# A change to a kernel

A Trainium2 kernel in raw Bass. Each change is traced through the code before it is run; then its result is given, and at the end why.

## The inputs

From the reference program:

~~~python
kernel_name = 'mk_vit_tower_cls_d2_tok_img768_r4_66144b'
~~~

The reference program's inputs, by name, type and shape:

~~~text
x: float32 [32, 3, 64, 64]
cls_tok: float32 [1, 1, 192]
L0_tok_W: float32 [192, 768]
L0_tok_b: float32 [192]
L0_attn_w_qkv: float32 [192, 576]
L0_attn_b_qkv: float32 [576]
L0_attn_w_l: float32 [12, 12]
L0_attn_b_l: float32 [12]
L0_attn_w_w: float32 [12, 12]
L0_attn_b_w: float32 [12]
L0_attn_w_proj: float32 [192, 192]
L0_attn_b_proj: float32 [192]
L0_ffn_norm_scale: float32 [192]
L0_ffn_gate_w: float32 [16, 192]
L0_ffn_gate_b: float32 [16]
L0_ffn_mlp1_w: float32 [16, 768, 192]
L0_ffn_mlp1_b: float32 [16, 768]
L0_ffn_mlp2_w: float32 [16, 192, 384]
L0_ffn_mlp2_b: float32 [16, 192]
L1_attn_Wb: float32 [192, 192]
L1_attn_bb: float32 [192]
L1_attn_Wd: float32 [192, 1]
L1_attn_bd: float32 [1]
L1_attn_Wi: float32 [192, 192]
L1_attn_bi: float32 [192]
L1_attn_gamma: float32 [192]
L1_attn_beta: float32 [192]
L1_ffn_router_w: float32 [192, 8]
L1_ffn_wi: float32 [8, 192, 768]
L1_ffn_wo: float32 [8, 768, 192]
~~~

## The kernel

This version passes the check below. Parts that the changes do not touch are left out, as marked.

~~~python
from contextlib import ExitStack
import concourse.bass as bass
from concourse import mybir
F32 = mybir.dt.float32
F32R = mybir.dt.float32r
ALU = mybir.AluOpType
ACT = mybir.ActivationFunctionType
AX_X = mybir.AxisListType.X
IMAGES, PATCHES, DIM = 32, 16, 192
SEQ = PATCHES + 1
TOKENS = IMAGES * SEQ
IMG_TILE = 7
TILE = IMG_TILE * SEQ
NTILES = -(-IMAGES // IMG_TILE)
TILE_IMGS = [min(IMG_TILE, IMAGES - IMG_TILE * i) for i in range(NTILES)]
ROWS = [n * SEQ for n in TILE_IMGS]
HALF = TOKENS // 2
KA, KB = 128, DIM - 128
PIX = 768
PIXC = PIX // 128
HEADS, HDIM = 12, 16
HG = HEADS // 2
HROWS = HG * SEQ
HD = HG * HDIM
# ... lines 25 to 29 left out
NBLK = DIM // 3
LIMIT = 7.0
EPS = 1e-5
# ... lines 33 to 36 left out
def layout(blocks):
    at, out = 0, {}
# ... lines 39 to 45 left out
PK2, PK2_COLS = layout([
    ("scale", DIM), ("gate_a", E0), ("gate_b", E0), ("gb", E0), ("b1", E0 * 6),
    ("wall_a", 7 * NBLK), ("wall_b", 7 * NBLK), ("ball", 7), ("gamma", DIM), ("beta", DIM),
    ("sel", NBLK), ("rout_a", E1), ("rout_b", E1)])
RW, RW_COLS = layout([
    ("ones", 128), ("bv", DIM), ("bw", HEADS * SEQ), ("b2", DIM)])
def build(nc, xp, tokw, rows, pk1, pk2, w0, w1, out):
    ctx = ExitStack()
    with ctx:
        def sb(name, shape, dt=F32, stack=ctx):
            return stack.enter_context(nc.sbuf_tensor(name, shape, dt))
        def sem(name):
            return ctx.enter_context(nc.semaphore(name))
        pk2_sb = sb("pk2_sb", [128, PK2_COLS])
        rows_sb = sb("rows_sb", [16, RW_COLS])
        ident = sb("ident", [128, 128])
        h = sb("h", [128, NTILES, DIM])
        xn = sb("xn", [128, NTILES, DIM])
        xw = sb("xw", [128, NTILES, DIM])
        xt = sb("xt", [128, 2, TOKENS])
        stats = sb("stats", [128, NTILES, 6])
# ... lines 67 to 73 stand in the diff
        grec = sb("grec", [128, NTILES])
        gexp = sb("gexp", [128, NTILES, E0])
        top8 = sb("top8", [128, NTILES, 8])
        above = sb("above", [128, NTILES, E0])
# ... lines 78 to 83 left out
        eps_col, half_pi_col = eps_t[:, 0:1], hpi_t[:, 0:1]
# ... lines 85 to 95 left out
        pk1_sb = sb("pk1_sb", [128, PK1_COLS], stack=early)
# ... lines 97 to 108 left out
        wmix = sb("wmix", [128, 2, HG * 2, SEQ], stack=early)
# ... lines 110 to 113 left out
        bvec = sb("bvec", [128, 3, HALF], stack=scan)
# ... lines 115 to 121 left out
        dec = sb("dec", [128, HALF], stack=scan)
# ... lines 123 to 129 left out
        rmat = sb("rmat", [128, SEQ, 3, 4, IMAGES // 2], stack=scan)
# ... lines 131 to 142 left out
        ps = ctx.enter_context(nc.psum_tensor("ps", [128, 8, 512], F32))
# ... lines 144 to 146 left out
        def p2(name, r=128):
            a, n = PK2[name]
            return pk2_sb[0:r, a:a + n]
# ... lines 150 to 154 left out
        tokw_in, rows_in, pk1_in, pk2_in, ident_in = (sem(n) for n in ("tokw_in", "rows_in", "pk1_in", "pk2_in", "ident_in"))
        xp_in = [sem(f"xp_in{i}") for i in range(NTILES)]
        cleared = sem("cleared")
        tok_mm, h0_ready = sem("tok_mm"), sem("h0_ready")
        ln = [dict(step=sem(f"ln{k}_step"), mean=sem(f"ln{k}_mean"), sd=sem(f"ln{k}_sd"),
                   xn=sem(f"ln{k}_xn")) for k in range(5)]
        tr = [dict(mm=sem(f"tr{k}_mm"), act=sem(f"tr{k}_act"), dve=sem(f"tr{k}_dve")) for k in range(5)]
        qk_mm, q_ready, k_ready, v_mm, v_ready = (sem(n) for n in ("qk_mm", "q_ready", "k_ready", "v_mm", "v_ready"))
# ... lines 163 to 166 left out
        wmix_ready, mix_mm, abd_ready, proj_mm, h1_ready = (
            sem(n) for n in ("wmix_ready", "mix_mm", "abd_ready", "proj_mm", "h1_ready"))
        ssq_ready, rms_sd, rms_rs, t_ready = (sem(n) for n in ("ssq_ready", "rms_sd", "rms_rs", "t_ready"))
# ... lines 170 to 174 left out
        b1_ready, hx_ready, hb_ready, bw_in = (sem(n) for n in ("b1_ready", "hx_ready", "hb_ready", "bw_in"))
# ... lines 176 to 180 left out
        wall_mm, bvec_ready, dec_ready, inj_ready = (sem(n) for n in ("wall_mm", "bvec_ready", "dec_ready", "inj_ready"))
        nsq_ready, norm_ready, ang_ready, sin_ready, rot_step, wq_ready = (
            sem(n) for n in ("nsq_ready", "norm_ready", "ang_ready", "sin_ready", "rot_step", "wq_ready"))
        scan_step = [sem(f"scan_step{k}") for k in range(2)]
        base2_ready, hz_act, hz_dve, ht_mm, ht_ready, h3_ready = (
            sem(n) for n in ("base2_ready", "hz_act", "hz_dve", "ht_mm", "ht_ready", "h3_ready"))
        stored = sem("stored")
# ... lines 188 to 193 stand in the diff
            dict(E=E1, C=C1, W2=W2C1, dram=w1, s=moe[1]),
        ]
        def periods(eng, n_experts, period):
            period(0, 0, 0, 0, True, True)
# ... lines 198 to 204 left out
        block = ctx.enter_context(nc.Block())
        @block.sync
        def _(sp):
            sp.dma_start(tokw_sb[:], tokw.rearrange("p (c d) -> p c d", d=DIM)).then_inc(tokw_in, 16)
# ... lines 209 to 216 stand in the diff
            def load2(layer, dram, e, k):
                n = layer["W2"]
                sp.dma_start(raw2[k][:, 0:n], dram[bass.ds(e, 1), :, 2 * W1C:2 * W1C + n].rearrange("a p c -> (a p) c"))\
                  .then_inc(layer["s"]["raw2"][k], 16)
            for n, layer in enumerate(LAYERS):
                s = layer["s"]
                for k in range(2):
                    if n:
                        sp.wait_ge(LAYERS[0]["s"]["w1_hi"], 2 * (E0 - 1 + k))
                        sp.wait_ge(LAYERS[0]["s"]["w1_lo"], 2 * (E0 - 1 + k))
                    load1(layer, layer["dram"], k, k)
                    if n:
                        sp.wait_ge(LAYERS[0]["s"]["w2_hi"], E0 - 1 + k)
                        sp.wait_ge(LAYERS[0]["s"]["w2_lo"], E0 - 1 + k)
                    load2(layer, layer["dram"], k, k)
                with sp.Fori(0, layer["E"] // 2 - 1) as i:
                    for k in range(2):
                        sp.wait_ge(s["w1_hi"], 4 * i + 2 * k + 2)
                        sp.wait_ge(s["w1_lo"], 4 * i + 2 * k + 2)
                        load1(layer, layer["dram"], 2 * i + 2 + k, k)
                        sp.wait_ge(s["w2_hi"], 2 * i + k + 1)
                        sp.wait_ge(s["w2_lo"], 2 * i + k + 1)
                        load2(layer, layer["dram"], 2 * i + 2 + k, k)
            for i in range(NTILES):
                sp.wait_ge(moe[1]["y"], NTILES * (E1 - 1) + i + 1)
                sp.dma_start(out[tile_cols(i), :], h[0:ROWS[i], i, :]).then_inc(stored, 16)
            sp.wait_ge(stored, 16 * NTILES)
# ... lines 244 to 256 stand in the diff
                act.activation(xt[:, 0, 0:4 * TILE].rearrange("p (t c) -> p t c", t=4),
                               ps[:, b0, :].rearrange("p (t c) -> p t c", t=4)[:, :, 0:TILE], ACT.Copy)\
                   .then_inc(tr[k]["act"], 1)
                act.activation(xt[:, 0, 4 * TILE:TOKENS], ps[:, b0 + 2, 0:ROWS[4]], ACT.Copy).then_inc(tr[k]["act"], 1)
                act.activation(xt[0:n, 1, 4 * TILE:TOKENS], ps[0:n, b0 + 2, 128:128 + ROWS[4]], ACT.Copy)\
                   .then_inc(tr[k]["act"], 1)
            def split_x(k, t):
                act.wait_ge(tr[t]["act"], 3)
                act.wait_ge(tr[t]["dve"], 1)
                act.activation(xa_hi[:], xt[:, 0, :], ACT.Copy).then_inc(xhi[k], 1)
                act.activation(xb_hi[:], xt[:, 1, :], ACT.Copy).then_inc(xhi[k], 1)
                act.activation(xb_hl[0:64, :], xt[0:64, 1, :], ACT.Copy).then_inc(xhi[k], 1)
            def split_w1(layer, e, k, pair, reused):
                s = layer["s"]
                act.wait_ge(s["raw1"][k], 16 * pair + 16)
                if reused:
                    act.wait_ge(s["up"], 6 * e - 6)
                for a in (0, W1C):
                    act.activation(w1_hi[k][:, a:a + W1C], raw1[k][:, a:a + W1C], ACT.Copy).then_inc(s["w1_hi"], 1)
# ... lines 276 to 283 left out
            act.wait_ge(pk1_in, 16)
            for c in range(2):
                act.wait_ge(qk_mm, 2 * c + 2)
                act.activation(k_sb[0:HD, c, :].rearrange("p (a b) -> p a b", a=2), ps[0:HD, 4 * c + 2:4 * c + 4, 0:HALF],
                               ACT.Identity, bias=p1("bqk")[0:HD, 2 + c:3 + c]).then_inc(k_ready, 1)
# ... lines 289 to 296 left out
            def mixed_out(n):
                act.wait_ge(lg_mm, n + 1)
                at = QUARTERS[n]
                act.activation(lg[0:HROWS, at, :], ps[0:HROWS, 4 + at, 0:HALF], ACT.Identity,
                               bias=p1("bl")[0:HROWS, at // 2:at // 2 + 1]).then_inc(lg_ready, 1)
            def exp_scores(n):
                act.wait_ge(lg_shift, n + 1)
                act.activation(prob[0:HROWS, QUARTERS[n], :], lg[0:HROWS, QUARTERS[n], :], ACT.Exp).then_inc(exp_ready, 1)
# ... lines 305 to 312 left out
            mixed_out(2)
            mixed_out(3)
            exp_scores(2)
            exp_scores(3)
# ... lines 317 to 325 stand in the diff
                act.wait_ge(rt[k]["shift"], 1)
                act.activation(gexp[:, :, 0:E], gexp[:, :, 0:E], ACT.Exp).then_inc(rt[k]["exp"], 1)
            def period0(p, k, pair, age, has_up, has_next):
                layer, s = LAYERS[0], moe[0]
                def linear(j):
# ... lines 331 to 334 left out
                    act.activation(lin[:, j, :].rearrange("p (a b) -> p a b", a=2), ps[:, slot:slot + 2, 0:HALF],
                                   ACT.Identity, bias=b1x[:, bass.ds(6 * p + 3 + j, 1)]).then_inc(s["lin"], 1)
# ... lines 337 to 355 left out
                if has_next:
                    split_w1(layer, p + 2, k, pair + 1, True)
                if not has_up:
# ... lines 359 to 361 left out
                    act.activation(comb_t[:, 4, 0:ROWS[4]], ps[0:E0, 4, 0:ROWS[4]], ACT.Copy).then_inc(ct_ready, 1)
                if has_up:
                    split_w2(layer, p, k, pair, age > 1)
                    high(2, p, k)
            exps(0, E0)
# ... lines 367 to 391 stand in the diff
            for c in range(3):
                act.activation(hz[0:64, c, 0:HALF].rearrange(halves, t=SEQ),
                               hs[0:64, :, c, :].rearrange("p t b -> p b t"), ACT.Copy).then_inc(hz_act, 1)
            for i, r in enumerate(ROWS):
                act.wait_ge(ht_mm, i + 1)
                act.activation(xw[0:r, i, :].rearrange("p (b c) -> p c b", c=3),
                               ps[0:r, i, 0:DIM].rearrange("p (c b) -> p c b", c=3), ACT.Copy).then_inc(ht_ready, 1)
            root(3)
            root(4)
            evac_transposed(4, 5, 128)
            split_x(1, 4)
            def period1(p, k, pair, age, has_up, has_next):
                layer, s = LAYERS[1], moe[1]
# ... lines 405 to 413 left out
                if has_next:
                    split_w1(layer, p + 2, k, pair + 1, True)
# ... lines 416 to 418 left out
        @block.gpsimd
        def _(pool):
            pool.memset(eps_t[:], EPS).then_inc(cleared, 1)
# ... lines 422 to 428 stand in the diff
                s = layer["s"]
                if reused:
                    pool.wait_ge(s["up"], 6 * e - 6)
                for n, a in enumerate((0, W1C)):
                    pool.wait_ge(s["w1_hi"], 2 * e + n + 1)
                    pool.tensor_tensor(w1_lo[k][:, a:a + W1C], raw1[k][:, a:a + W1C], w1_hi[k][:, a:a + W1C].bitcast(F32),
                                       ALU.subtract).then_inc(s["w1_lo"], 1)
            def low_w2(layer, e, k, pair, reused):
# ... lines 437 to 440 left out
                pool.tensor_tensor(w2_lo[k][:, 0:n], raw2[k][:, 0:n], w2_hi[k][:, 0:n].bitcast(F32), ALU.subtract)\
                    .then_inc(s["w2_lo"], 1)
            def make_period(layer):
                def period(p, k, pair, age, has_up, has_next):
                    if has_next:
                        low_w1(layer, p + 2, k, pair + 1, True)
# ... lines 447 to 449 left out
            pool.wait_ge(pk1_in, 16)
            pool.wait_ge(ln[0]["xn"], NTILES)
            for i, r in enumerate(ROWS):
                pool.tensor_tensor(h[0:r, i, :], h[0:r, i, :], p1("bp", r), ALU.add).then_inc(hb_ready, 1)
            low_w1(LAYERS[0], 0, 0, 0, False)
            low_w1(LAYERS[0], 1, 1, 0, False)
            pool.wait_ge(ln[1]["xn"], NTILES)
# ... lines 457 to 464 stand in the diff
            for i, r in enumerate(ROWS):
                pool.tensor_tensor(h[0:r, i, :], h[0:r, i, :], xn[0:r, i, :], ALU.add).then_inc(hx_ready, 1)
                pool.wait_ge(hx_ready, NTILES + 2 + i)
                pool.tensor_tensor(h[0:r, i, :], h[0:r, i, :], p2("beta", r), ALU.add).then_inc(base2_ready, 1)
            pool.wait_ge(rot_step, DQ_STEP)
# ... lines 470 to 475 stand in the diff
            def row_stats(k, src, ready):
                s = ln[k]
                for i, r in enumerate(ROWS):
                    ready(i)
                    dve.bn_stats(stats[0:r, i, :], src[0:r, i, :]).then_inc(s["step"], 1)
                for i, r in enumerate(ROWS):
                    dve.wait_ge(s["step"], i + 1)
                    dve.bn_aggr(mv[0:r, i, :], stats[0:r, i, :]).then_inc(s["mean"], 1)
            def layer_norm(k, src, ready):
                s = ln[k]
                row_stats(k, src, ready)
# ... lines 487 to 496 stand in the diff
            def evac_transposed(k, b0, n=KB):
                dve.wait_ge(tr[k]["mm"], NTILES)
                dve.tensor_copy(xt[0:n, 1, 0:4 * TILE].rearrange("p (t c) -> p t c", t=4),
                                ps[0:n, b0 + 1, :].rearrange("p (t c) -> p t c", t=4)[:, :, 0:TILE]).then_inc(tr[k]["dve"], 1)
            def split_x(k):
                dve.wait_ge(xhi[k], 1)
                dve.tensor_tensor(xa_lo[:], xt[:, 0, :], xa_hi[:].bitcast(F32), ALU.subtract).then_inc(xlo[k], 1)
                dve.wait_ge(xhi[k], 2)
                dve.tensor_tensor(xb_hl[64:128, :], xt[64:128, 1, :], xb_hi[64:128, :].bitcast(F32), ALU.subtract)\
                   .then_inc(xlo[k], 1)
            def router(k, E, top, on_probs):
                s, n = rt[k], [0]
                def step(ins):
                    n[0] += 1
                    ins.then_inc(s["step"], 1)
# ... lines 512 to 521 left out
                def logits():
                    dve.wait_ge(s["mm"], NTILES)
                    bank = ps[:, 6, 0:NTILES * E].rearrange("p (t e) -> p t e", e=E)
                    for tiles, m in ((slice(0, 4), TILE), (slice(4, 5), ROWS[4])):
                        n[0] += 1
                        if k == 0:
                            dve.tensor_tensor(gl[0:m, tiles, 0:E], bank[0:m, tiles, :], p2("gb", m).unsqueeze(1)
                                              .to_broadcast([m, tiles.stop - tiles.start, E]), ALU.add).then_inc(s["step"], 1)
                        else:
                            dve.tensor_copy(gl[0:m, tiles, 0:E], bank[0:m, tiles, :]).then_inc(s["step"], 1)
                    dve.wait_ge(s["step"], n[0])
                    step(dve.tensor_reduce(gmax[:], g, AX_X, ALU.max))
                    dve.tensor_tensor(x, g, each(gmax[:]), ALU.subtract).then_inc(s["shift"], 1)
# ... lines 535 to 548 left out
                def places(d0, d1):
                    d = d0
                    while d < d1:
# ... lines 552 to 555 left out
                        step(dve.tensor_tensor(b[:, :, d:E], a[:, :, d:E], a[:, :, 0:E - d], ALU.add))
                        d *= 2
                def weights():
                    place = same[(E.bit_length() - 1) % 2][:, :, 0:E]
                    step(dve.tensor_tensor(place, place, each(count[:]), ALU.add))
                    step(dve.scalar_tensor_tensor(place, place, float(top), equal[:, :, 0:E], ALU.is_le, ALU.mult))
                    step(dve.tensor_tensor(place, place, above[:, :, 0:E], ALU.add))
                    if not on_probs:
                        dve.wait_ge(s["exp"], 1)
                    last = dve.tensor_tensor(c, place, x, ALU.mult)
                    if not on_probs:
                        step(last)
                        normalize(c)
                        last = dve.tensor_tensor(c, c, each(grec[:]), ALU.mult)
# ... lines 570 to 580 stand in the diff
                dve.wait_ge(qk_mm, 2 * c + 1)
                dve.tensor_scalar(q_sb[0:HD, c, :].rearrange("p (a b) -> p a b", a=2), ps[0:HD, 4 * c:4 * c + 2, 0:HALF],
                                  p1("bqk")[0:HD, c:c + 1], HDIM ** -0.5, ALU.add, ALU.mult).then_inc(q_ready, 1)
            for c in range(2):
                dve.wait_ge(q_ready, c + 1)
                for g in range(HG):
                    dve.tensor_scalar(qd[0:HD, c, :, g * SEQ:(g + 1) * SEQ], q_sb[0:HD, c, :].rearrange("p (b n) -> p b n", n=SEQ),
                                      p1("head")[0:HD, g:g + 1], None, ALU.mult).then_inc(qd_ready, 1)
            delta = p1("delta", HROWS).unsqueeze(1).to_broadcast([HROWS, 2 * HEADS, SEQ])
            for mix, name, ready in ((lmix, "wl", lmix_ready), (wmix, "ww", wmix_ready)):
                dve.tensor_tensor(mix[0:HROWS].rearrange("p a g n -> p (a g) n"),
                                  p1(name, HROWS).unsqueeze(2).to_broadcast([HROWS, 2 * HEADS, SEQ]), delta, ALU.mult)\
                   .then_inc(ready, 1)
            by_image = [HROWS, IMAGES // 2, SEQ]
            def shift(n):
                at = QUARTERS[n]
                x = lg[0:HROWS, at, :].rearrange("p (b m) -> p b m", m=SEQ)
                dve.wait_ge(lg_ready, n + 1)
                dve.tensor_reduce(smax[0:HROWS, at, :], x, AX_X, ALU.max).then_inc(smax_ready, 1)
# ... lines 600 to 602 left out
            def normalize_probs(n):
                at = QUARTERS[n]
                y = prob[0:HROWS, at, :].rearrange("p (b m) -> p b m", m=SEQ)
                dve.wait_ge(exp_ready, n + 1)
                dve.tensor_reduce(ssum[0:HROWS, at, :], y, AX_X, ALU.add).then_inc(ssum_ready, 1)
                dve.wait_ge(ssum_ready, n + 1)
                dve.reciprocal(srec[0:HROWS, at, :], ssum[0:HROWS, at, :]).then_inc(srec_ready, 1)
# ... lines 610 to 620 left out
            for i, r in enumerate(ROWS):
# ... lines 622 to 625 left out
                by = [r, HEADS, ni, SEQ]
                dve.tensor_tensor(abd[i % 2][0:r, :, 0:r].rearrange("p g (b n) -> p g b n", n=SEQ),
                                  ps[0:r, 4 + i % 2, 0:HEADS * SEQ].rearrange("p (g n) -> p g n", n=SEQ).unsqueeze(2)
                                  .to_broadcast(by),
# ... lines 630 to 647 stand in the diff
            dve.tensor_copy(b1v[:, :, 0:C0], p2b[:, :, 0:C0]).then_inc(b1_ready, 1)
            dve.tensor_scalar(b1v[:, :, C0:6], p2b[:, :, C0:6], 1.0, None, ALU.add).then_inc(b1_ready, 1)
            evac_transposed(2, 0, 128)
            split_x(0)
            def add_expert(s, p, k, i, age):
                r = ROWS[i]
# ... lines 654 to 656 left out
                dve.scalar_tensor_tensor(h[0:r, i, :], ps[0:r, DOWN_BANKS[i], 0:DIM], comb[0:r, i, bass.ds(p - 1, 1)],
                                         h[0:r, i, :], ALU.mult, ALU.add).then_inc(s["y"], 1)
            def bias_rows():
                dve.wait_ge(moe[0]["y"], NTILES * (E0 - 1))
                for i, r in enumerate(ROWS):
                    dve.wait_ge(b2_mm, i + 1)
                    dve.tensor_tensor(h[0:r, i, :], ps[0:r, BIAS_BANKS[i], 0:DIM], h[0:r, i, :], ALU.add)\
# ... lines 664 to 666 left out
            def period0(p, k, pair, age, has_up, has_next):
                s = moe[0]
                def gate(j):
# ... lines 670 to 673 left out
                    dve.tensor_scalar(glu[:, j, :].rearrange("p (a b) -> p a b", a=2), ps[:, slot:slot + 2, 0:HALF],
                                      b1x[:, bass.ds(6 * p + j, 1)], LIMIT, ALU.add, ALU.min).then_inc(s["glu"], 1)
# ... lines 676 to 679 left out
                def value(j):
# ... lines 681 to 684 left out
                    dve.tensor_tensor(aval[:, j, :], gact[:, j, :], lin[:, j, :], ALU.mult).then_inc(s["aval"], 1)
# ... lines 686 to 691 left out
                def add(i):
# ... lines 693 to 720 left out
                add(2)
                if has_up:
                    value(2)
                add(3)
                add(4)
# ... lines 726 to 729 left out
            layer_norm(2, h, lambda i: dve.wait_ge(moe[0]["y"], NTILES * (E0 - 1) + i + 1))
            evac_transposed(3, 5)
            n = [0]
            def part(ins):
                n[0] += 1
                ins.then_inc(rot_step, 1)
            def step(ins):
# ... lines 737 to 743 stand in the diff
            dve.wait_ge(norm_ready, 1)
            step(dve.tensor_scalar(norm[:], norm[:], 1e-8, None, ALU.max))
            part(dve.tensor_scalar(turns[:], norm[:], 0.25 / PI, MAGIC, ALU.mult, ALU.add))
            step(dve.tensor_scalar(half_ang[:], norm[:], 0.5, None, ALU.mult))
            step(dve.tensor_scalar(turns[:], turns[:], MAGIC, None, ALU.subtract))
            step(dve.scalar_tensor_tensor(half_ang[:], turns[:], -TWO_PI_HI, half_ang[:], ALU.mult, ALU.add))
            step(dve.scalar_tensor_tensor(half_ang[:], turns[:], -TWO_PI_LO, half_ang[:], ALU.mult, ALU.add))
            dve.tensor_scalar(half_ang[:], half_ang[:], 3.1415925, -3.1415925, ALU.min, ALU.max).then_inc(ang_ready, 1)
            dve.wait_ge(ang_ready, 1)
            dve.scalar_tensor_tensor(habs[:], half_ang[:], -1.0, half_ang[:], ALU.mult, ALU.max).then_inc(ang_ready, 1)
            step(dve.reciprocal(rnorm[:], norm[:]))
            part(dve.tensor_tensor(bun[:, 0, :], bvec[:, 2, :], rnorm[:], ALU.mult))
# ... lines 756 to 762 stand in the diff
            step(dve.scalar_tensor_tensor(dq[:], qv[:], 2.0, d2, ALU.mult, ALU.mult))
            assert n[0] == DQ_STEP
            part(dve.tensor_tensor(qq[:], dq[:], qv[:], ALU.mult))
            part(dve.tensor_tensor(qx[:, 0:2, :], dq[:, 0:2, :], qv[:, 1:3, :], ALU.mult))
            part(dve.tensor_tensor(qx[:, 2, :], dq[:, 0, :], qv[:, 2, :], ALU.mult))
            dve.wait_ge(rot_step, DQ_STEP + 1)
            step(dve.tensor_tensor(bsq[:], d2, qq[:], ALU.subtract))
            def entry(o, c):
                return rmat[:, :, o, c, :].rearrange("p t b -> p b t")
            def by_image(ap):
                return ap.rearrange("p (b t) -> p b t", t=SEQ)
            for o, (a, b) in enumerate(((1, 2), (2, 0), (0, 1))):
                part(dve.tensor_tensor(entry(o, o), by_image(bsq[:, a, :]), by_image(qq[:, b, :]), ALU.subtract))
            dve.wait_ge(wq_ready, 1)
# ... lines 777 to 783 stand in the diff
                for chain in range(2):
                    im = slice(chain * QI, (chain + 1) * QI)
                    if t > 1:
                        dve.wait_ge(scan_step[chain], 2 * t - 2)
                    dve.tensor_tensor(prod[:, :, :, im], rmat[:, t, :, :, im], hs[:, t - 1, :, im].unsqueeze(1)
                                      .to_broadcast([128, 3, 4, QI]), ALU.mult).then_inc(scan_step[chain], 1)
                for chain in range(2):
                    im = slice(chain * QI, (chain + 1) * QI)
                    dve.wait_ge(scan_step[chain], 2 * t - 1)
                    dve.tensor_reduce(hs[:, t, 0:3, im], prod[:, :, :, im].rearrange("p o c b -> p o b c"), AX_X, ALU.add)\
                       .then_inc(scan_step[chain], 1)
            for chain in range(2):
                dve.wait_ge(scan_step[chain], 2 * SEQ - 2)
# ... lines 797 to 800 left out
            row_stats(3, xw, lambda i: dve.wait_ge(ht_ready, i + 1))
            for i, r in enumerate(ROWS):
                dve.wait_ge(ln[3]["mean"], i + 1)
                dve.scalar_tensor_tensor(xw[0:r, i, :], xw[0:r, i, :], mv[0:r, i, 0:1], p2("gamma", r), ALU.subtract,
                                         ALU.mult).then_inc(t_ready, 1)
            dve.wait_ge(ln[3]["sd"], 1)
            dve.reciprocal(rstd[:], sd[:]).then_inc(ln[3]["step"], 1)
            dve.wait_ge(ln[3]["step"], NTILES + 1)
# ... lines 809 to 813 left out
            layer_norm(4, h, lambda i: dve.wait_ge(h3_ready, i + 1))
# ... lines 815 to 817 left out
            def period1(p, k, pair, age, has_up, has_next):
                s = moe[1]
                for j in range(C1):
                    if has_up:
# ... lines 822 to 825 left out
                        dve.scalar_tensor_tensor(hid_lo[k][:, j, :].rearrange("p (a b) -> p a b", a=2),
                                                 ps[:, slot:slot + 2, 0:HALF], 0.0,
                                                 hid_hi[k][:, j, :].bitcast(F32).rearrange("p (a b) -> p a b", a=2),
                                                 ALU.max, ALU.subtract).then_inc(s["hid_lo"], 1)
# ... lines 830 to 845 left out
        def _(pe):
            def transposes(k, src, ready, b0, twice):
                for i, r in enumerate(ROWS):
# ... lines 849 to 852 left out
                    ins = pe.transpose(ps[0:KB, b, c:c + r], src[0:r, i, 128:DIM], ident[0:r, 0:r])
                    if twice:
                        ins = pe.matmul(ps[KB:128, b, c:c + r], src[0:r, i, 128:DIM], ident[0:r, 0:r], start=True,
                                        stop=True, skip_group_check=True)
                    ins.then_inc(tr[k]["mm"], 1)
# ... lines 858 to 860 left out
            def group(dst, pairs):
                for n, (a, b) in enumerate(pairs):
                    ins = pe.matmul(dst, a, b, start=(n == 0), stop=(n == len(pairs) - 1), skip_group_check=True)
                return ins
            pe.wait_ge(tokw_in, 16)
            for i, r in enumerate(ROWS):
                pe.wait_ge(xp_in[i], 16)
                a = PIXC * TILE * i
                group(ps[0:r, i, 0:DIM], [(xp_sb[:, a + c * r:a + (c + 1) * r], tokw_sb[:, c, :]) for c in range(PIXC)])\
                    .then_inc(tok_mm, 1)
            pe.wait_ge(ident_in, 16)
            transposes(0, xn, lambda i: pe.wait_ge(ln[0]["xn"], i + 1), 5, False)
            xt_ready(0)
            pe.wait_ge(pk1_in, 16)
            for n, (c, which) in enumerate(((0, 0), (0, 1), (1, 0), (1, 1))):
                w0_ = which * DIM + c * HD
                for kc, (name, kk) in enumerate((("wqkv_a", KA), ("wqkv_b", KB))):
                    for hh in range(2):
                        ins = pe.matmul(ps[0:HD, 2 * n + hh, 0:HALF], p1(name, kk)[:, w0_:w0_ + HD],
# ... lines 880 to 885 stand in the diff
                group(ps[0:r, i, 0:DIM], [
                    (rw("ones")[:, 0:r], rw("bv")),
                    (xt[0:KA, 0, tile_cols(i)], p1("wqkv_a")[:, 2 * DIM:3 * DIM]),
                    (xt[0:KB, 1, tile_cols(i)], p1("wqkv_b", KB)[:, 2 * DIM:3 * DIM])]).then_inc(v_mm, 1)
            pe.wait_ge(v_ready, NTILES)
            pe.wait_ge(k_ready, 2)
            def scores(n):
                hf, ih = QUARTERS[n] // 2, QUARTERS[n] % 2
                pe.wait_ge(qd_ready, (hf + 1) * HG)
                for b in range(IMAGES // 2):
                    img = ih * (IMAGES // 2) + b
                    ins = pe.matmul(ps[0:HROWS, QUARTERS[n], b * SEQ:(b + 1) * SEQ], qd[0:HD, hf, img, :],
                                    k_sb[0:HD, hf, img * SEQ:(img + 1) * SEQ], start=True, stop=True, skip_group_check=True)
                ins.then_inc(sc_mm, 1)
            def mix_scores(n):
# ... lines 901 to 903 left out
                group(ps[0:HROWS, 4 + QUARTERS[n], 0:HALF], [
                    (lmix[0:HROWS, hf, gh * HG:(gh + 1) * HG].rearrange("p g n -> p (g n)"), sco[0:HROWS, 2 * hf + ih, :])
# ... lines 906 to 910 left out
            mix_scores(1)
            scores(3)
            mix_scores(2)
# ... lines 914 to 920 stand in the diff
                pe.wait_ge(prob_ready, 4)
                if i >= 2:
                    pe.wait_ge(abd_ready, i - 1)
                pairs = []
                for hf, K in ((0, HROWS + 1), (1, HROWS)):
                    both = prob[0:K, 2 * hf:2 * hf + 2, :].rearrange("p a b -> p (a b)")
                    pairs.append((both[:, tile_cols(i)], wmix[0:K, hf].rearrange("p g n -> p (g n)")))
                group(ps[0:r, 4 + i % 2, 0:HEADS * SEQ], pairs).then_inc(mix_mm, 1)
            def attend(i):
                r = ROWS[i]
                pe.wait_ge(abd_ready, i + 1)
                for q in range(HEADS // 2):
                    at = 32 * (q % 4)
                    b, c = (q // 4, 128 * i) if i < 4 else (2, 128 * (q // 4))
                    ins = group(ps[at:at + 32, b, c:c + r],
                                [(v_pad[0:r, i, g, :], abd[i % 2][0:r, g, 0:r]) for g in (2 * q, 2 * q + 1)])
                ins.then_inc(tr[1]["mm"], 1)
# ... lines 938 to 943 left out
            for i, r in enumerate(ROWS):
                group(ps[0:r, 3 + i, 0:DIM], [
                    (xt[0:KA, 0, tile_cols(i)], p1("wp_a")),
                    (xt[0:KB, 1, tile_cols(i)], p1("wp_b", KB))]).then_inc(proj_mm, 1)
            transposes(2, xw, lambda i: pe.wait_ge(t_ready, i + 1), 0, True)
            xt_ready(2)
            pe.wait_ge(pk2_in, 16)
            pe.wait_ge(h1_ready, NTILES)
            for i, r in enumerate(ROWS):
                group(ps[0:r, 6, i * E0:(i + 1) * E0], [
                    (xt[0:KA, 0, tile_cols(i)], p2("gate_a")),
                    (xt[0:KB, 1, tile_cols(i)], p2("gate_b", KB))]).then_inc(rt[0]["mm"], 1)
            def up(layer, p, k, age):
# ... lines 957 to 960 left out
                for j in range(6):
# ... lines 962 to 977 left out
                    for n, (w, x) in enumerate(parts):
                        for hh in range(2):
                            ins = pe.matmul(ps[:, slot + hh, 0:HALF], w, x[:, hh * HALF:(hh + 1) * HALF], start=(n == 0),
                                            stop=(n == len(parts) - 1), skip_group_check=True)
                    ins.then_inc(s["up"], 1)
            def down(layer, p, k, age, has_up):
# ... lines 984 to 987 left out
                for i, r in enumerate(ROWS):
# ... lines 989 to 1000 left out
                    group(ps[0:r, DOWN_BANKS[i], 0:DIM], pairs).then_inc(s["down"], 1)
# ... lines 1002 to 1015 left out
            def bias_rows():
# ... lines 1017 to 1019 left out
                for i, r in enumerate(ROWS):
# ... lines 1021 to 1023 left out
                for i, r in enumerate(ROWS):
                    if i >= 3:
                        pe.wait_ge(base_ready, i - 2)
                    pe.matmul(ps[0:r, BIAS_BANKS[i], 0:DIM], comb_t[:, i, 0:r], rw("b2", E0), start=True, stop=True)\
                      .then_inc(b2_mm, 1)
            x_split(0)
# ... lines 1030 to 1046 stand in the diff
                    at = ps[0:r, i, c * NBLK:(c + 1) * NBLK]
                    if b <= HALF:
                        ins = pe.transpose(at, hz[0:64, c, a:b], ident[0:64, 0:64])
                    elif a >= HALF:
                        ins = pe.transpose(at, hz[64:128, c, a:b], ident[64:128, 64:128])
                    else:
                        ins = pe.matmul(at, hz[:, c, a:b], p2("sel"), start=True, stop=True, skip_group_check=True)
                ins.then_inc(ht_mm, 1)
            transposes(4, xn, lambda i: pe.wait_ge(ln[4]["xn"], i + 1), 5, True)
            xt_ready(4)
            for i, r in enumerate(ROWS):
                group(ps[0:r, 6, i * E1:(i + 1) * E1], [
                    (xt[0:KA, 0, tile_cols(i)], p2("rout_a")),
                    (xt[0:KB, 1, tile_cols(i)], p2("rout_b", KB))]).then_inc(rt[1]["mm"], 1)
            x_split(1)
            periods(pe, E1, make_period(LAYERS[1], rt[1], lambda: None))
def lay_out(a):
# ... lines 1064 to 1072 left out
        for name, (at, width) in where.items():
# ... lines 1074 to 1084 left out
    tokb[0:TILE:SEQ] = a["cls_tok"].reshape(DIM)
    tokw = np.concatenate([tokw, tokb], axis=1)
    bqkv = a["L0_attn_b_qkv"]
    rows = pack(RW, RW_COLS, {
        "ones": np.ones((1, 128), np.float32), "bv": bqkv[None, 2 * DIM:],
        "bw": np.repeat(a["L0_attn_b_w"], SEQ)[None], "b2": a["L0_ffn_mlp2_b"]}, 16)
    wqkv_a, wqkv_b = ab(a["L0_attn_w_qkv"])
    wp_a, wp_b = ab(a["L0_attn_w_proj"])
    wl, ww = (np.repeat(a[name].reshape(2, HG, HEADS), SEQ, axis=1) for name in ("L0_attn_w_l", "L0_attn_w_w"))
    at = np.arange(HROWS)
    pk1 = pack(PK1, PK1_COLS, {
        "ident": np.eye(128, dtype=np.float32), "wqkv_a": wqkv_a, "wqkv_b": wqkv_b,
        "bqk": bqkv[0:2 * DIM].reshape(4, HD).T, "wl": np.concatenate([wl[0], wl[1]], axis=1),
        "head": (np.arange(HD)[:, None] // HDIM == np.arange(HG)).astype(np.float32),
        "bl": np.repeat(a["L0_attn_b_l"].reshape(2, HG), SEQ, axis=1).T, "ww": np.concatenate([ww[0], ww[1]], axis=1),
        "delta": (at[:, None] % SEQ == np.arange(SEQ)).astype(np.float32),
        "mask": (np.arange(TILE)[:, None] // SEQ == np.arange(IMG_TILE)).astype(np.float32),
# ... lines 1102 to 1109 stand in the diff
    rout_a, rout_b = ab(a["L1_ffn_router_w"])
    b1 = a["L0_ffn_mlp1_b"].reshape(E0, F0, 2).transpose(0, 2, 1).reshape(E0 * 6, 128).T
    pk2 = pack(PK2, PK2_COLS, {
        "scale": every_row(a["L0_ffn_norm_scale"]), "gamma": every_row(a["L1_attn_gamma"]), "beta": every_row(a["L1_attn_beta"]),
        "gate_a": gate_a, "gate_b": gate_b, "gb": np.broadcast_to(a["L0_ffn_gate_b"], (128, E0)), "b1": b1,
        "wall_a": wall_a, "wall_b": wall_b,
        "ball": np.concatenate([ball, ball]), "sel": np.concatenate([np.eye(NBLK, dtype=np.float32)] * 2),
        "rout_a": rout_a, "rout_b": rout_b})
    def expert_blocks(first, second):
        E, C = first.shape[0], second.shape[1] // 128
        tail = first[:, KA:DIM]
        second = second.reshape(E, C, 128, DIM).transpose(0, 2, 1, 3).reshape(E, 128, C * DIM)
        return np.concatenate([first[:, 0:KA], np.concatenate([tail, tail], axis=1), second], axis=2)
# ... lines 1123 to 1125 left out
    return {"xp": xp, "tokw": tokw, "rows": rows, "pk1": pk1, "pk2": pk2, "w0": w0, "w1": w1}
# ... lines 1127 to 1140 left out
~~~

## The check

Each version is built for the chip and then run in the instruction-level simulator with its race detector on. The run must end, and the outputs must be finite and agree with the reference within bounds. A version can fail by a data race, a semaphore race, a deadlock, NaN or inf, wrong values, a read of memory that it has not written, or a refusal by the build. The simulator fills memory that was never written with NaN and refuses most reads of bytes that still belong to an earlier tile.

## Change 1, to the kernel above

~~~diff
--- before.py
+++ after.py
@@ -67,7 +67,9 @@
         mv = sb("mv", [128, NTILES, 2])
         sd = sb("sd", [128, NTILES])
         rstd = sb("rstd", [128, NTILES])
-        ssq = sb("ssq", [128, NTILES])
+        squares = sb("squares", [128, 2, NTILES])
+        roots = sb("roots", [128, 2, NTILES])
+        rroots = sb("rroots", [128, 2, NTILES])
         gl = sb("gl", [128, NTILES, E0])
         gmax = sb("gmax", [128, NTILES])
         gsum = sb("gsum", [128, NTILES])
@@ -188,6 +190,7 @@
         DOWN_BANKS = (0, 1, 2, 6, 7)
         BIAS_BANKS = (5, 3, 4, 5, 3)
         QUARTERS = (0, 2, 1, 3)
+        CLEARED = 7
         DQ_STEP = 15
         LAYERS = [
             dict(E=E0, C=C0, W2=W2C0, dram=w0, s=moe[0]),
@@ -209,8 +212,11 @@
             for i in range(NTILES):
                 cols = slice(PIXC * TILE * i, PIXC * (TILE * i + ROWS[i]))
                 sp.dma_start(xp_sb[:, cols], xp[:, cols]).then_inc(xp_in[i], 16)
-                if i == 0:
-                    sp.dma_start(rows_sb[:], rows).then_inc(rows_in, 16)
+            sp.dma_start(pk1_sb[:], pk1).then_inc(pk1_in, 16)
+            sp.dma_start(rows_sb[:], rows).then_inc(rows_in, 16)
+            sp.dma_start(wmix[HROWS:HROWS + 1, 0].rearrange("p g n -> p (g n)"),
+                         rows[0:1, RW["bw"][0]:RW["bw"][0] + HEADS * SEQ]).then_inc(bw_in, 16)
+            sp.dma_start(pk2_sb[:], pk2).then_inc(pk2_in, 16)
             def load1(layer, dram, e, k):
                 sp.dma_start(raw1[k][:], dram[bass.ds(e, 1), :, 0:2 * W1C].rearrange("a p c -> (a p) c"))\
                   .then_inc(layer["s"]["raw1"][k], 16)
@@ -244,13 +250,9 @@
         @block.scalar
         def _(act):
             act.dma_start(ident[:], pk1[:, 0:128]).then_inc(ident_in, 16)
-            act.dma_start(pk1_sb[:], pk1).then_inc(pk1_in, 16)
-            act.dma_start(pk2_sb[:], pk2).then_inc(pk2_in, 16)
-            act.dma_start(wmix[HROWS:HROWS + 1, 0].rearrange("p g n -> p (g n)"),
-                          rows[0:1, RW["bw"][0]:RW["bw"][0] + HEADS * SEQ]).then_inc(bw_in, 16)
             def root(k):
                 act.wait_ge(ln[k]["mean"], NTILES)
-                act.wait_ge(cleared, 8)
+                act.wait_ge(cleared, CLEARED)
                 act.activation(sd[:], mv[:, :, 1], ACT.Sqrt, bias=eps_col).then_inc(ln[k]["sd"], 1)
             def evac_transposed(k, b0, n=KB):
                 act.wait_ge(tr[k]["mm"], NTILES)
@@ -317,9 +319,9 @@
             split_w1(LAYERS[0], 0, 0, 0, False)
             split_w1(LAYERS[0], 1, 1, 0, False)
             evac_transposed(1, 0)
-            root(1)
-            act.wait_ge(ssq_ready, 2)
-            act.activation(sd[:], ssq[:], ACT.Sqrt, bias=eps_col).then_inc(rms_sd, 1)
+            act.wait_ge(ssq_ready, 4)
+            act.wait_ge(cleared, CLEARED)
+            act.activation(roots[:], squares[:], ACT.Sqrt, bias=eps_col).then_inc(rms_sd, 1)
             evac_transposed(2, 0, 128)
             split_x(0, 2)
             def exps(k, E):
@@ -367,25 +369,32 @@
             periods(act, E0, period0)
             root(2)
             evac_transposed(3, 5)
-            split_w1(LAYERS[1], 0, 0, 0, False)
-            split_w1(LAYERS[1], 1, 1, 0, False)
-            halves = "p (b t) -> p b t"
+            def wall_out(func, dst, n, half):
+                bank, a = 2 * (n // 2) + half, 64 * (n % 2)
+                act.wait_ge(wall_mm, bank + 1)
+                return act.activation(dst, ps[a:a + 64, bank, 0:HALF], func, bias=p2("ball")[a:a + 64, n:n + 1])
             for c in range(3):
-                act.wait_ge(wall_mm, c + 1)
-                act.activation(bvec[:, c, :], ps[:, c, 0:HALF], ACT.Identity, bias=p2("ball")[:, c:c + 1])\
-                   .then_inc(bvec_ready, 1)
-            act.wait_ge(wall_mm, 4)
-            act.activation(dec[:], ps[:, 6, 0:HALF], ACT.Sigmoid, bias=p2("ball")[:, 6:7]).then_inc(dec_ready, 1)
+                wall_out(ACT.Identity, bvec[0:64, c, :], c, 0).then_inc(bvec_ready, 1)
             act.wait_ge(nsq_ready, 1)
             act.activation(norm[:], norm[:], ACT.Sqrt).then_inc(norm_ready, 1)
-            for c in range(3):
-                act.wait_ge(wall_mm, 5 + c)
-                act.activation(rmat[:, :, c, 3, :].rearrange("p t b -> p b t"),
-                               ps[:, 3 + c, 0:HALF].rearrange(halves, t=SEQ), ACT.Identity,
-                               bias=p2("ball")[:, 3 + c:4 + c]).then_inc(inj_ready, 1)
+            for half in range(2):
+                wall_out(ACT.Sigmoid, dec[64 * half:64 * half + 64, :], 3, half).then_inc(dec_ready, 1)
             act.wait_ge(ang_ready, 2)
             act.activation(sin_h[:], half_ang[:], ACT.Sin).then_inc(sin_ready, 1)
             act.activation(cos_h[:], habs[:], ACT.Sin, scale=-1.0, bias=half_pi_col).then_inc(sin_ready, 1)
+            halves = "p (b t) -> p b t"
+            for half in range(2):
+                for c in range(2):
+                    bank, a, o = 4 + half, 64 * c, 64 * half
+                    act.wait_ge(wall_mm, bank + 1)
+                    act.activation(rmat[o:o + 64, :, c, 3, :].rearrange("p t b -> p b t"),
+                                   ps[a:a + 64, bank, 0:HALF].rearrange(halves, t=SEQ), ACT.Identity,
+                                   bias=p2("ball")[a:a + 64, 4 + c:5 + c]).then_inc(inj_ready, 1)
+            act.wait_ge(wall_mm, 8)
+            act.activation(rmat[:, :, 2, 3, :].rearrange("p t b -> p b t"), ps[:, 6, 0:HALF].rearrange(halves, t=SEQ),
+                           ACT.Identity, bias=p2("ball")[:, 6:7]).then_inc(inj_ready, 1)
+            split_w1(LAYERS[1], 0, 0, 0, False)
+            split_w1(LAYERS[1], 1, 1, 0, False)
             for chain in range(2):
                 act.wait_ge(scan_step[chain], 2 * SEQ - 2)
             act.wait_ge(hx_ready, NTILES + 1)
@@ -422,7 +431,6 @@
             pool.memset(hpi_t[:], PI / 2).then_inc(cleared, 1)
             pool.memset(h[:], 0.0).then_inc(cleared, 1)
             pool.memset(mv[:], 1.0).then_inc(cleared, 1)
-            pool.memset(ssq[:], 1.0).then_inc(cleared, 1)
             pool.memset(gl[:], 0.0).then_inc(cleared, 1)
             pool.memset(v_pad[:], 0.0).then_inc(cleared, 1)
             def low_w1(layer, e, k, pair, reused):
@@ -457,8 +465,6 @@
             for i, r in enumerate(ROWS):
                 pool.tensor_tensor(h[0:r, i, :], h[0:r, i, :], xn[0:r, i, :], ALU.add).then_inc(hx_ready, 1)
             periods(pool, E0, make_period(LAYERS[0]))
-            low_w1(LAYERS[1], 0, 0, 0, False)
-            low_w1(LAYERS[1], 1, 1, 0, False)
             pool.wait_ge(tr[3]["mm"], NTILES)
             pool.memset(hz[:], 0.0).then_inc(hx_ready, 1)
             pool.wait_ge(ln[2]["xn"], NTILES)
@@ -470,6 +476,8 @@
             pool.wait_ge(sin_ready, 2)
             pool.tensor_tensor(wq[:], dq[:], cos_h[:].unsqueeze(1).to_broadcast([128, 3, HALF]), ALU.mult)\
                 .then_inc(wq_ready, 1)
+            low_w1(LAYERS[1], 0, 0, 0, False)
+            low_w1(LAYERS[1], 1, 1, 0, False)
             periods(pool, E1, make_period(LAYERS[1]))
         @block.vector
         def _(dve):
@@ -487,10 +495,6 @@
                 dve.wait_ge(s["sd"], 1)
                 dve.reciprocal(rstd[:], sd[:]).then_inc(s["step"], 1)
                 dve.wait_ge(s["step"], NTILES + 1)
-                if k == 1:
-                    dve.tensor_tensor(ssq[:], mv[:, :, 1], rstd[:], ALU.mult).then_inc(ssq_ready, 1)
-                    dve.wait_ge(ssq_ready, 1)
-                    dve.tensor_tensor(ssq[:], ssq[:], rstd[:], ALU.mult).then_inc(ssq_ready, 1)
                 for i, r in enumerate(ROWS):
                     dve.tensor_scalar(xn[0:r, i, :], src[0:r, i, :], mv[0:r, i, 0:1], rstd[0:r, i:i + 1], ALU.subtract,
                                       ALU.mult).then_inc(s["xn"], 1)
@@ -570,11 +574,13 @@
                     last.then_inc(s["comb"], 1)
                 return logits, probs, largest, places, weights
             dve.memset(prob[96:128], 1.0).then_inc(cleared, 1)
-            dve.wait_ge(cleared, 8)
-            for i, r in enumerate(ROWS):
+            dve.wait_ge(cleared, CLEARED)
+            def embedded(i):
+                r = ROWS[i]
                 dve.wait_ge(tok_mm, i + 1)
                 dve.tensor_tensor(h[0:r, i, :], ps[0:r, i, 0:DIM], tokw_sb[0:r, PIXC, :], ALU.add).then_inc(h0_ready, 1)
-            layer_norm(0, h, lambda i: dve.wait_ge(h0_ready, i + 1))
+                dve.wait_ge(h0_ready, i + 1)
+            layer_norm(0, h, embedded)
             evac_transposed(0, 5)
             dve.wait_ge(pk1_in, 16)
             for c in range(2):
@@ -630,18 +636,31 @@
                                   p1("mask", r)[:, 0:ni].unsqueeze(1).unsqueeze(3).to_broadcast(by), ALU.mult)\
                    .then_inc(abd_ready, 1)
             evac_transposed(1, 0)
-            for i, r in enumerate(ROWS):
+            def attended(i):
+                r = ROWS[i]
                 dve.wait_ge(proj_mm, i + 1)
                 dve.wait_ge(hb_ready, i + 1)
                 dve.tensor_tensor(h[0:r, i, :], ps[0:r, 3 + i, 0:DIM], h[0:r, i, :], ALU.add).then_inc(h1_ready, 1)
-            layer_norm(1, h, lambda i: dve.wait_ge(h1_ready, i + 1))
+                dve.wait_ge(h1_ready, i + 1)
+            row_stats(1, h, attended)
+            dve.wait_ge(ln[1]["mean"], NTILES)
+            dve.tensor_copy(squares[:, 0, :], mv[:, :, 1]).then_inc(ssq_ready, 1)
+            dve.tensor_scalar(squares[:, 1, :], mv[:, :, 1], EPS, None, ALU.add).then_inc(ssq_ready, 1)
+            dve.wait_ge(ssq_ready, 2)
+            dve.reciprocal(squares[:, 1, :], squares[:, 1, :]).then_inc(ssq_ready, 1)
+            dve.wait_ge(ssq_ready, 3)
+            dve.tensor_tensor(squares[:, 1, :], squares[:, 1, :], mv[:, :, 1], ALU.mult).then_inc(ssq_ready, 1)
             dve.wait_ge(rms_sd, 1)
-            dve.wait_ge(ln[1]["xn"], NTILES)
-            dve.reciprocal(rstd[:], sd[:]).then_inc(rms_rs, 1)
+            dve.reciprocal(rroots[:], roots[:]).then_inc(rms_rs, 1)
             dve.wait_ge(rms_rs, 1)
+            for i, r in enumerate(ROWS):
+                dve.tensor_scalar(xn[0:r, i, :], h[0:r, i, :], mv[0:r, i, 0:1], rroots[0:r, 0, i:i + 1], ALU.subtract,
+                                  ALU.mult).then_inc(ln[1]["xn"], 1)
             dve.wait_ge(pk2_in, 16)
             for i, r in enumerate(ROWS):
-                dve.scalar_tensor_tensor(xw[0:r, i, :], xn[0:r, i, :], rstd[0:r, i:i + 1], p2("scale", r), ALU.mult, ALU.mult)\
+                dve.wait_ge(ln[1]["xn"], i + 1)
+                dve.scalar_tensor_tensor(xw[0:r, i, :], xn[0:r, i, :], rroots[0:r, 1, i:i + 1], p2("scale", r), ALU.mult,
+                                         ALU.mult)\
                    .then_inc(t_ready, 1)
             b1v = b1x[:].rearrange("p (e j) -> p e j", j=6)
             p2b = p2("b1").rearrange("p (e j) -> p e j", j=6)
@@ -737,7 +756,12 @@
                 part(ins)
                 dve.wait_ge(rot_step, n[0])
             part(dve.memset(hs[:, :, 3, :], 1.0))
-            dve.wait_ge(bvec_ready, 3)
+            for c in range(3):
+                bank, a = 2 * (c // 2) + 1, 64 * (c % 2)
+                dve.wait_ge(wall_mm, bank + 1)
+                dve.tensor_scalar(bvec[64:128, c, :], ps[a:a + 64, bank, 0:HALF], p2("ball")[a:a + 64, c:c + 1], None,
+                                  ALU.add).then_inc(bvec_ready, 1)
+            dve.wait_ge(bvec_ready, 6)
             step(dve.tensor_tensor(bsq[:], bvec[:], bvec[:], ALU.mult))
             step(dve.tensor_tensor(norm[:], bsq[:, 0, :], bsq[:, 1, :], ALU.add))
             dve.tensor_tensor(norm[:], norm[:], bsq[:, 2, :], ALU.add).then_inc(nsq_ready, 1)
@@ -756,7 +780,7 @@
             part(dve.scalar_tensor_tensor(bun[:, 1, :], bvec[:, 1, :], -1.0, rnorm[:], ALU.mult, ALU.mult))
             step(dve.tensor_tensor(bun[:, 2, :], bvec[:, 0, :], rnorm[:], ALU.mult))
             by = [128, 3, HALF]
-            dve.wait_ge(dec_ready, 1)
+            dve.wait_ge(dec_ready, 2)
             d2 = dec[:].unsqueeze(1).to_broadcast(by)
             dve.wait_ge(sin_ready, 1)
             step(dve.tensor_tensor(qv[:], bun[:], sin_h[:].unsqueeze(1).to_broadcast(by), ALU.mult))
@@ -777,7 +801,7 @@
             for o, c, pair, w, op in ((0, 1, 0, 2, ALU.subtract), (0, 2, 2, 1, ALU.add), (1, 0, 0, 2, ALU.add),
                                       (1, 2, 1, 0, ALU.subtract), (2, 0, 2, 1, ALU.subtract), (2, 1, 1, 0, ALU.add)):
                 part(dve.tensor_tensor(entry(o, c), by_image(qx[:, pair, :]), by_image(wq[:, w, :]), op))
-            dve.wait_ge(inj_ready, 3)
+            dve.wait_ge(inj_ready, 5)
             step(dve.tensor_copy(hs[:, 0, 0:3, :], rmat[:, 0, :, 3, :]))
             QI = IMAGES // 4
             for t in range(1, SEQ):
@@ -880,6 +904,7 @@
                                         xt[0:kk, kc, hh * HALF:(hh + 1) * HALF], start=(kc == 0), stop=(kc == 1),
                                         skip_group_check=True)
                 ins.then_inc(qk_mm, 1)
+            pe.wait_ge(rows_in, 16)
             for i, r in enumerate(ROWS):
                 pe.wait_ge(q_ready, (1, 1, 1, 1, 2)[i])
                 pe.wait_ge(k_ready, (0, 0, 1, 1, 1)[i]) if i >= 2 else None
@@ -914,7 +939,7 @@
             mix_scores(3)
             pe.wait_ge(wmix_ready, 1)
             pe.wait_ge(bw_in, 16)
-            pe.wait_ge(cleared, 8)
+            pe.wait_ge(cleared, CLEARED)
             pe.wait_ge(v_ready, NTILES)
             def mix(i):
                 r = ROWS[i]
@@ -1030,17 +1055,16 @@
             periods(pe, E0, make_period(LAYERS[0], rt[0], bias_rows))
             transposes(3, xn, lambda i: pe.wait_ge(ln[2]["xn"], i + 1), 5, False)
             xt_ready(3)
-            for n in (0, 1, 2, 6, 3, 4, 5):
-                for kc, (name, kk) in enumerate((("wall_a", KA), ("wall_b", KB))):
-                    for hh in range(2):
-                        ins = pe.matmul(ps[hh * 64:(hh + 1) * 64, n, 0:HALF], p2(name, kk)[:, n * NBLK:(n + 1) * NBLK],
-                                        xt[0:kk, kc, hh * HALF:(hh + 1) * HALF], start=(kc == 0), stop=(kc == 1),
-                                        skip_group_check=True)
-                ins.then_inc(wall_mm, 1)
+            for n in range(4):
+                for hh in range(2):
+                    w = slice(2 * n * NBLK, min(2 * n + 2, 7) * NBLK)
+                    at = ps[0:128, 2 * n + hh, 0:HALF] if n < 3 else ps[hh * 64:(hh + 1) * 64, 6, 0:HALF]
+                    group(at, [(p2(name, kk)[:, w], xt[0:kk, kc, hh * HALF:(hh + 1) * HALF])
+                               for kc, (name, kk) in enumerate((("wall_a", KA), ("wall_b", KB)))]).then_inc(wall_mm, 1)
             pe.wait_ge(hz_act, 3)
             pe.wait_ge(hz_dve, 3)
             pe.wait_ge(hx_ready, NTILES + 1)
-            pe.wait_ge(inj_ready, 3)
+            pe.wait_ge(inj_ready, 5)
             for i, r in enumerate(ROWS):
                 a, b = tile_cols(i).start, tile_cols(i).stop
                 for c in range(3):
@@ -1102,8 +1126,8 @@
         "wp_a": wp_a, "wp_b": wp_b, "bp": every_row(a["L0_attn_b_proj"])})
     def comps(w):
         return w.reshape(-1, NBLK, 3).transpose(0, 2, 1).reshape(-1, DIM)
-    wall = np.concatenate([comps(a["L1_attn_Wb"]), comps(a["L1_attn_Wi"]), np.repeat(a["L1_attn_Wd"], NBLK, axis=1)], axis=1)
-    ball = np.concatenate([comps(a["L1_attn_bb"]), comps(a["L1_attn_bi"]), np.repeat(a["L1_attn_bd"], NBLK)[None]], axis=1)
+    wall = np.concatenate([comps(a["L1_attn_Wb"]), np.repeat(a["L1_attn_Wd"], NBLK, axis=1), comps(a["L1_attn_Wi"])], axis=1)
+    ball = np.concatenate([comps(a["L1_attn_bb"]), np.repeat(a["L1_attn_bd"], NBLK)[None], comps(a["L1_attn_bi"])], axis=1)
     ball = ball.reshape(7, NBLK).T
     wall_a, wall_b = ab(wall)
     gate_a, gate_b = ab(a["L0_ffn_gate_w"].T)
~~~

### Trace

1. Hunks in order.
 - Buffers: `ssq` goes; `squares`, `roots`, `rroots` [128, 2, 5] come.
 - `CLEARED = 7` is added.
 - SP now issues `pk1`, `rows`, the `wmix` row and `pk2` after the `xp` tiles. The scalar queue keeps only `ident`.
 - `root` waits on `cleared` 7. `root(1)` and the old rms root become one Sqrt over `squares`, gated by `ssq_ready` 4.
 - The wall evacuation on ScalarE is rewritten over banks 0 and 2 to 6, and `split_w1(LAYERS[1])` moves after it.
 - Pool loses the `ssq` memset, and `low_w1(LAYERS[1])` moves behind `wq`.
 - VectorE drops the `k == 1` branch, interleaves `embedded` and `attended` with the statistics, and computes the layer 1 norm inline. It also evacuates half of `bvec` and waits on `dec_ready` 2 and `inj_ready` 5.
 - PE gains the `rows_in` wait, waits on `cleared` 7, packs the wall matmuls in pairs and waits on `inj_ready` 5.
 - The host reorders `wall` and `ball` to b, d, i.

2. Does `cleared` reach exactly 7? Pool: `eps_t`, `hpi_t`, `h`, `mv`, `gl`, `v_pad`, which is 6. VectorE: `memset(prob[96:128])`, 1. Total 7, and each printed wait asks for all of them, so no subset can satisfy it.

3. Input DMAs. Each has its own semaphore with one increment of 16. SP issues them with no wait, so moving them cannot block. Readers: PE, ScalarE and Pool wait on `pk1_in`, as does VectorE before `q_sb`. PE waits on `bw_in` before mix. `rw("ones")` and `rw("bv")` are first read, in the printed lines, in the v matmuls, now behind `pe.wait_ge(rows_in, 16)`. VectorE waits on `pk2_in` before `p2("scale")`. The `wmix` row lies on partition HROWS = 102, while VectorE's mix product writes 0:102, so they are disjoint.

4. `embedded(i)`: waits on `tok_mm` i+1, adds bank i into `h`, then waits on its own `h0_ready` i+1; `ready(i)` returns and `bn_stats` reads. Trip 0 waits 1, trip 2 waits 3, trip 4 waits 5. PE may be writing bank i+1 meanwhile, which is a different bank. Pool's `bp` add waits on `ln[0]["xn"]` 5, after every read of `h` there. `tokw_sb` is covered because PE waited on `tokw_in` before `tok_mm`. `attended` has the same form over banks 3 to 7, behind `hb_ready` i+1.

5. Are `squares` fully written before ScalarE reads all 128 partitions? `mv` is memset to 1.0, and rows 0:r are overwritten by `bn_aggr`. VectorE waits on mean 5. Copy to plane 0 (1), var+eps to plane 1 (2), wait 2, reciprocal (3), wait 3, multiply by var (4). ScalarE waits on 4, so no partial count passes, and `roots` is written whole. `rroots` follows `rms_sd` 1, and its readers follow `rms_rs` 1. Unused rows hold 1 and 1/(1+eps), which are finite.

6. Arithmetic of that norm. Old: ssq = var * rstd * rstd = var/(var+eps), then the root of ssq+eps. New plane 1 is var/(var+eps) and the Sqrt bias adds eps. Plane 0 gives sqrt(var+eps). `xn` uses `rroots[0:r, 0, i:i+1]` and `xw` uses plane 1. They agree.

7. Waits that went with removed code. `ln[1]["sd"]` and step value 6 have no remaining printed waiter for k = 1. `ln[1]["xn"]` still gets 5 increments, which Pool waits for before adding `xn` into `h`, so the VectorE reads of `h` are finished. `xw` reads `xn` after wait i+1. `sd` is now rewritten by `root(2)` only, after `ln[2]` mean, long after the `rstd` reciprocal of norm 0.

8. Wall matmuls. n=0: columns 0:128 into banks 0, 1. n=1: 128:256 into 2, 3. n=2: 256:384 into 4, 5. n=3: columns 384:min(8,7)*64=448, so M=64, into bank 6 at partitions 0 and 64. `wall_mm` after bank b is b+1 for 0 to 5; bank 6 gives 7 and 8. Each group is finished before the next opens. The halves of bank 6 lie in different quadrants, so `first_mm` of the second does not touch the first (the Trainium skill, PSUM page: the zero region is bank times written quadrants). Output of 272 floats fits one bank.

9. Were the banks free? Transposes 3 used banks 5 to 7, and `xt_ready(3)` follows their evacuation. Banks 0 to 4 held expert and bias results; `transposes(3)` waits on `ln[2]["xn"]`, which follows the VectorE additions. Nothing is outstanding in the printed lines.

10. Block mapping. The host order is b0 b1 b2 d i0 i1 i2. `wall_out` n=0: bank 0, a=0; n=1: bank 0, a=64; n=2: bank 2, a=0; n=3, half 1: bank 2+1, a=64, which holds d for the second half. `ball` is duplicated on both 64-row halves, so `p2("ball")[a:a+64, n]` is block n. VectorE for half 1: banks 1, 1, 3, waits 2, 2, 4. Injection: bank 4+half, a=64c, columns 4, 5, output rows 64*half; i2 from bank 6 after wait 8 with column 6. All values land where the old ones did.

11. Bank collisions. ScalarE reads banks 0, 0, 2 while VectorE reads 1, 1, 3 and PE writes later banks. ScalarE's `dec` reads (bank 2, then 3, rows 64:128) follow `nsq_ready`, which comes after VectorE finished bank 3 through `bvec_ready` 6. None overlap.

12. Operand legality. Input at partition 64 with output at 0, or the reverse, has an engine reading one quadrant and writing another. The Trainium skill's VectorE page models R and W start quadrants separately, and states a refusal only for differing SBUF inputs. Each instruction here has one PSUM tensor and a pointer scalar starting at the same partition a. PSUM is read as fp32. For a shifted ScalarE output the skill gives no restriction, so a little risk stays.

13. Counts. `bvec_ready`: 3 from ScalarE plus 3 from VectorE, one wait at 6. `dec_ready`: 2. `inj_ready`: 4+1 = 5, on both waits. The new VectorE instructions do not use `part`, so `DQ_STEP` stays 15.

14. Deadlock? ScalarE: bvec, wait nsq, norm, dec, wait ang 2, sin, injections, `split_w1`, scan wait. VectorE: bvec 6, nsq, norm, ang, dec 2, sin, and `wq_ready` from Pool. Pool makes `wq` before `low_w1`, so it does not depend on the moved splits. PE's eight groups need none of them. SP's layer 1 first loads wait only on layer 0 counters. No cycle appears.

15. Later writes. PE's `ht` matmuls overwrite banks 0 to 4 after `inj_ready` 5, issued after every ScalarE wall read, and `hz_dve` 3, which follows VectorE's reads. `scan` buffers reuse memory whose layout is left out, but VectorE's new first write waits on `wall_mm` 2, behind `xt_ready(3)` and norm 2. The moved splits write `w1_hi` and `w1_lo` later than before, still past the layer 0 readers. `halves` is defined before its three uses.

16. Weighing: no fault was found. The riskiest new access is the partition-shifted evacuation of `bvec` by two engines, closed by `dve.wait_ge(bvec_ready, 6)` together with `act.wait_ge(wall_mm, bank + 1)`. The forecast is a pass, with residual doubt over the hidden buffer layout and the shifted outputs.

Verdict before the run: it passes the check (chance of passing: 88 in 100).

### Result

The version passed the check.

## Why change 1 passed

A near version failed with a data race:

~~~text
RaceCondition: Single-core race (core 0)
READ(rows_sb) without proper synchronization with prior op WRITE(rows_sb) that updates rows_in to 16, but this READ only waited on rows_in >= 0. The prior op is SDMA packets on HWDGE queue of SP (qSPDynamicHW) engines 0,1,2,3,4,5,6,7,8,9,10,11,12,13,14,15 (#7 on engine 0).
Prior Instruction I-59 :  SP DMACopy out=[dt.float32@rows_sb_set:[[716, 16], [1, 716]]] in=[dt.float32@in_rows_set:[[716, 16], [1, 716]]] queue=qSPDynamicHW mode=Copy oob_is_err=True cce_op=AluOpType.bypass single_packet=False ant_dge_precooked=True  update:S[rows_in]+=16
[cut]
~~~

From that version to this one:

~~~diff
--- before.py
+++ after.py
@@ -905,4 +905,5 @@
                                         skip_group_check=True)
                 ins.then_inc(qk_mm, 1)
+            pe.wait_ge(rows_in, 16)
             for i, r in enumerate(ROWS):
                 pe.wait_ge(q_ready, (1, 1, 1, 1, 2)[i])
~~~

The easiest place to break was the bias row of the v matmuls. The change issues `sp.dma_start(rows_sb[:], rows).then_inc(rows_in, 16)` on SP after all `xp` tiles and after `pk1`. PE reads that buffer in `(rw("ones")[:, 0:r], rw("bv"))`. PE's earlier printed waits on input transfers name `tokw_in`, `xp_in`, `ident_in` and `pk1_in`; none of them counts the `rows` transfer.

The line that keeps it right is `pe.wait_ge(rows_in, 16)`, placed before that loop. The near version lacks exactly this line. Its message names WRITE(rows_sb) by the SP DMACopy that updates `rows_in` to 16, and a READ that "only waited on rows_in >= 0". The reading instruction is cut from the message; likely it is the first v matmul on PE.

The deciding rule is in the Trainium skill's DMA page: the ordering a kernel author has is the completion semaphore, and once the full increment of 16 on it has arrived, the transfer's data has landed. Here a wait on `pk1_in`, or on any `xp_in`, cannot stand in for `rows_in`: those transfers are issued on SP before `rows`. One wait is enough for PE's later read of `rw("b2", E0)` too, since it comes later on the same engine and the buffer is not rewritten in the printed lines.

The trace in hindsight. The forecast was right. Step 3 decided it: it places the first printed read of `rw("ones")` and `rw("bv")` behind `pe.wait_ge(rows_in, 16)`, the one line the near version lacks. One sentence of step 7 is false as written: `sd` is not rewritten by `root(2)` only, since `root(3)` and `root(4)` write it later too. `root(2)` is only the next writer after norm 0, so the conclusion about the norm 0 reciprocal stands. Recounted: `cleared` reaches 6 + 1 = 7, `wall_mm` 8, `bvec_ready` 6, `inj_ready` 5. The pass settles, for the build and the simulator, step 12's doubt on reads at partition 64 written to partition 0 and the reverse; behaviour on a chip is not run. Step 15 rested on the left-out layout of the `scan` buffers and step 9 partly on left-out expert code; the pass shows no fault there.

To carry over. When a load is moved to another place or queue, check each engine that reads its buffer: it is enough that, before the first read, the engine waits for the full count on that load's own semaphore, or for a signal that another engine sends after such a wait; a wait on a transfer issued earlier on the same queue does not cover it.
